# A change to a kernel

A Trainium2 kernel in raw Bass. Each change is traced through the code before it is run; then its result is given, and at the end why.

## The inputs

The reference program's inputs, by name, type and shape:

~~~text
x: float32 [8, 256, 512]
pos_BxS: int32 [8, 256]
cond_2048: float32 [8, 512]
mask_1x1xSxS_ff0: float32 [1, 1, 256, 256]
L0_cond_ln1_w: float32 [512]
L0_cond_ln1_tw: float32 [512, 512]
L0_cond_ln2_w: float32 [512]
L0_cond_ln2_tw: float32 [512, 512]
L0_cond_Wq: float32 [512, 512]
L0_cond_Wk: float32 [64, 512]
L0_cond_Wv: float32 [64, 512]
L0_cond_Wo: float32 [512, 512]
L0_cond_Wg: float32 [2048, 512]
L0_cond_Wu: float32 [2048, 512]
L0_cond_Wd: float32 [512, 2048]
L1_cond_Wqkv: float32 [1536, 512]
L1_cond_q_bias: float32 [512]
L1_cond_v_bias: float32 [512]
L1_cond_scale_mul_log: float32 [1, 16, 1, 1]
L1_cond_Wproj: float32 [512, 512]
L1_cond_bproj: float32 [512]
L1_cond_Wada: float32 [3072, 512]
L1_cond_bada: float32 [3072]
L1_cond_Wfc1: float32 [2048, 512]
L1_cond_bfc1: float32 [2048]
L1_cond_Wfc2: float32 [512, 2048]
L1_cond_bfc2: float32 [512]
L2_cond_W_ada: float32 [1024, 512]
L2_cond_b_ada: float32 [1024]
L2_cond_Wq: float32 [512, 512]
L2_cond_Wkd: float32 [128, 512]
L2_cond_Wku: float32 [128, 128]
L2_cond_Wvu: float32 [128, 128]
L2_cond_Wo: float32 [512, 512]
L3_cond_W1: float32 [8, 64, 256]
L3_cond_b1: float32 [8, 256]
L3_cond_W2: float32 [8, 256, 64]
L3_cond_b2: float32 [8, 64]
L3_cond_emb_W: float32 [512, 1024]
L3_cond_emb_b: float32 [1024]
L3_cond_ln_g: float32 [512]
L3_cond_ln_b: float32 [512]
L3_cond_out_W: float32 [512, 512]
L3_cond_out_b: float32 [512]
~~~

## The kernel

This version passes the check below. Parts that the changes do not touch are left out, as marked.

~~~python
import math
from contextlib import ExitStack
import concourse.bass as bass
import numpy as np
from concourse import mybir
F32 = mybir.dt.float32
F32R = mybir.dt.float32r
I32 = mybir.dt.int32
ACT = mybir.ActivationFunctionType
ALU = mybir.AluOpType
AX = mybir.AxisListType.X
TOK = 2048
NB = 4
ADA_TILES = 48
COLS = {}
def _cols():
    at = 0
    for name, n in (("ln1_w", 4), ("ln2_w", 4), ("bada1", 24), ("bproj", 4), ("q_bias", 4), ("bfc1", 16),
                    ("bfc2", 4), ("bada2", 8), ("emb_b", 8), ("ln_g", 4), ("ln_b", 4), ("out_b", 4),
                    ("b1", 16), ("b2", 4), ("sml", 4), ("invf", 1), ("eps6", 1), ("eps5", 1)):
        COLS[name] = at
        at += n
    return at
NCOL = _cols()
UNIT = 2048
class Queue:
    def __init__(self, sem):
        self.sem, self.n, self.items, self.seen = sem, 0, [], {}
    def wait(self, *tokens):
        for t in tokens:
            if t is None:
                continue
            if isinstance(t, list):
                self.wait(*t)
                continue
            sem, value = t
            if self.seen.get(id(sem), 0) < value:
                self.seen[id(sem)] = value
                self.items.append((None, sem, value))
    def __call__(self, fn, *tokens):
        self.wait(*tokens)
        self.n += 1
        self.items.append((fn, self.sem, 1))
        return (self.sem, self.n)
    def quiet(self, fn, *tokens):
        self.wait(*tokens)
        self.items.append((fn, None, 0))
    def dma(self, fn, sem, count, *tokens):
        self.wait(*tokens)
        self.items.append((fn, sem, 16))
        return (sem, 16 * count)
    def run(self, eng):
        for fn, sem, value in self.items:
            if fn is None:
                eng.wait_ge(sem, value)
            else:
                ins = fn(eng)
                if sem is not None:
                    ins.then_inc(sem, value)
class Ring:
    def __init__(self, bufs):
        self.bufs, self.free, self.at = bufs, [[] for _ in bufs], 0
    def take(self):
        n = len(self.bufs)
        idle = [i for i in range(n) if self.free[(self.at + i) % n] is not None]
        assert idle, "all in use"
        k = (self.at + idle[0]) % n
        self.at = (k + 1) % n
        free, self.free[k] = self.free[k], None
        return k, self.bufs[k], free
def halves(ap):
    return ap.rearrange("p (b s) -> p b s", b=2)
def program(nc, xT, pos, condT, biasd, cols, vbrow, consts, tab2, wpack, adaw, out):
    ctx = ExitStack()
    with ctx:
        def sb(name, shape, dt=F32, st=ctx):
            return st.enter_context(nc.sbuf_tensor(name, shape, dt))
        def sem(name):
            return ctx.enter_context(nc.semaphore(name))
        P, A, D, G, S = (Queue(sem(n)) for n in ("s_pe", "s_act", "s_dve", "s_pool", "s_sp"))
        X = sb("X", [128, 4, TOK])
        W = sb("W", [128, 4, 2, UNIT], F32R)
        ST = sb("ST", [128, 2, 512])
        T = sb("T", [128, 2, 512])
        MEAN = sb("MEAN", [128, 512])
        RSTD = sb("RSTD", [128, 512])
        FB = sb("FB", [128, 3, 512])
        ident = sb("ident", [128, 128])
        ones = sb("ones", [128, 128])
        bd32 = sb("bd32", [128, 128])
        rotm = sb("rotm", [128, 2, 128])
        CV = sb("CV", [128, NCOL])
        ADA = sb("ADA", [128, ADA_TILES, 8])
        CT = sb("CT", [128, 2, 4, 8])
        GB = sb("GB", [128, 4, 8])
        SM = sb("SM", [128, 4])
        NM = sb("NM", [128, 4, 12])
        R4 = sb("R4", [128, 8])
        R16 = sb("R16", [128, 2, 2, 16])
        mhalf = sb("mhalf", [128, 16])
        banks = [ctx.enter_context(nc.psum_tensor(f"B{i}", [128, 512], F32)) for i in range(8)]
        SP = Ring(banks[0:4])
        TP = Ring(banks[4:6])
        DP = Ring(banks[6:8])
        F = Ring([FB[:, i, :] for i in range(3)])
        NMR = Ring([NM[:, i, :] for i in range(4)])
        def col(name, i=0):
            return CV[:, COLS[name] + i:COLS[name] + i + 1]
        s_c, s_x, s_o = sem("s_c"), sem("s_x"), sem("s_o")
        nconst = [0]
        def const(dst, src):
            nconst[0] += 1
            return S.dma(lambda e: e.dma_start(dst, src), s_c, nconst[0])
        const(ident[:, :], consts[0])
        const(bd32[:, :], consts[1])
        const(rotm[:, 0, :], consts[2])
        const(rotm[:, 1, :], consts[3])
        const(CV[:, :], cols)
        T_CONST = const(CT[:, 0, :, :], condT)
        xload = []
        for n in range(NB):
            sx = sem(f"s_x{n}")
            xload.append(S.dma(lambda e, n=n: e.dma_start(X[:, :, 512 * n:512 * n + 512], xT[:, :, 512 * n:512 * n + 512]),
                               sx, 1))
        G(lambda e: e.memset(mhalf[:, :], -0.5))
        T_ONES = G(lambda e: e.memset(ones[:, :], 1.0))
        T_SILU = A(lambda e: e.activation(CT[:, 1, :, :], CT[:, 0, :, :], ACT.Silu), T_CONST)
        for q in (P, A, D, G):
            q.wait(T_CONST, T_ONES)
        s_st = [sem("s_st0"), sem("s_st1")]
        st_n = [0, 0]
        stage = Ring([ST[:, i, :] for i in range(2)])
        wready, wfree = {}, [None] * 4
        def stage_load(src):
            k, buf, free = stage.take()
            st_n[k] += 1
            return k, buf, S.dma(lambda e: e.dma_start(buf, src), s_st[k], st_n[k], *free)
        def load(u, pieces=4):
            s = u % 4
            for p in range(pieces):
                k, buf, t = stage_load(wpack[:, u * UNIT + 512 * p:u * UNIT + 512 * p + 512])
                hi, lo = (W[:, s, i, 512 * p:512 * p + 512] for i in (0, 1))
                th = G(lambda e, hi=hi, buf=buf: e.tensor_scalar(hi, buf, 1.0, 0.0, ALU.mult, ALU.add), t, wfree[s])
                tl = G(lambda e, hi=hi, lo=lo, buf=buf: e.tensor_tensor(lo, buf, hi.bitcast(F32), ALU.subtract), th)
                stage.free[k] = [tl]
            wready[u] = tl
        def wv(u, off, k, n, c0, c1):
            a = off + k * n
            return tuple(W[:, u % 4, i, a + c0:a + c1] for i in (0, 1))
        ada_tok = {}
        def ada(j):
            k, buf, t = stage_load(adaw[:, 512 * j:512 * j + 512])
            kb, bank, free = DP.take()
            which = 1 if (8 <= j < 32 or j >= 40) else 0
            for c in range(4):
# ... lines 156 to 171 left out
            ada_tok[j] = td
        def product(bank, parts, x_w_ready, n=512, closes=True):
            P.wait(*x_w_ready)
            last = len(parts) - 1
            for i, (w, x) in enumerate(parts):
                P.quiet(lambda e, w=w, x=x, i=i: e.matmul(bank, w[0], x[0], start=(i == 0), stop=False))
                P.quiet(lambda e, w=w, x=x: e.matmul(bank, w[0], x[1], start=False, stop=False))
                fn = lambda e, w=w, x=x, i=i: e.matmul(bank, w[1], x[0], start=False, stop=(i == last))
                if i < last:
                    P.quiet(fn)
            return P(fn)
        def split(hi, lo, src, ready, ehi=None, elo=None):
            if ehi is A:
                th = A(lambda e: e.activation(hi, src, ACT.Copy), *ready)
            else:
                th = D(lambda e: e.tensor_copy(hi, src), *ready)
            q = elo or D
            tl = q(lambda e: e.tensor_tensor(lo, src, hi.bitcast(F32), ALU.subtract), th, *ready)
            return [th, tl]
        norm_free = {"T0": [], "T1": [], "MEAN": [], "RSTD": [], "R4": []}
        def total(ready):
            k, bank, free = DP.take()
            tp = P(lambda e: e.matmul(bank[:, :], ones[:, :], T[:, 0, :], start=True, stop=True), *ready, *free)
            return k, bank, tp
        def norm_stats(src, ready, centred, eps):
# ... lines 197 to 224 left out
            k, bank, free = DP.take()
            P.wait(prev, *free)
            for m in range(4):
                tp = P(lambda e, m=m, bank=bank: e.matmul(bank[:, m:m + 1], T[:, 0, 128 * m:128 * m + 128], ones[:, 0:1],
# ... lines 229 to 235 left out
            k, bank, free = DP.take()
            P.wait(t, *free)
            for m in range(4):
                tp = P(lambda e, m=m, bank=bank: e.matmul(
# ... lines 240 to 246 left out
        def norm_final(src, hdst, n, scale_j, shift_j, free, toks, act=None):
            tr, tm = norm_free["stats"]
            for c in range(4):
# ... lines 250 to 255 left out
                if shift_j is None:
                    for b in range(2):
                        sc = ADA[:, scale_j + c, 2 * n + b:2 * n + b + 1]
                        h = slice(256 * b, 256 * b + 256)
                        t2 = D(lambda e, f=f, s=s, sc=sc, h=h: e.scalar_tensor_tensor(
                            f[:, h], s[:, h], sc, RSTD[:, h], ALU.mult, ALU.mult), t, *ff)
                    tl = [t2]
                else:
                    t = D(lambda e, f=f, s=s: e.tensor_tensor(f, s, RSTD[:, :], ALU.mult), t, *ff)
                    for b in range(2):
                        sc = ADA[:, scale_j + c, 2 * n + b:2 * n + b + 1]
                        sh = ADA[:, shift_j + c, 2 * n + b:2 * n + b + 1]
                        h = slice(256 * b, 256 * b + 256)
                        t2 = A(lambda e, f=f, sc=sc, sh=sh, h=h: e.activation(
                            f[:, h], f[:, h], act or ACT.Identity, bias=sh, scale=sc), t)
                    tl = [t2]
                hi, lo = hdst(c)
                sp = split(hi, lo, f, tl + free, None, G)
                F.free[k] = sp
                toks += sp
                norm_free["MEAN"] = norm_free["RSTD"] = toks[-2:]
                yield
        def run(steps):
            for _ in steps:
                pass
        def xs(n):
            return lambda c: X[:, c, 512 * n:512 * n + 512]
        xready = [[xload[n]] for n in range(NB)]
        def attention(L, u0, hfree0, prefetch, hook):
            st = ExitStack()
            nh = 2 if L == 0 else 4
            hd = 64 if L == 0 else 32
            with st:
                H = sb(f"H_{L}", [128, 2, 4, 512], F32R, st)
                Q = sb(f"Q_{L}", [128, 2, 2, 512], F32R, st)
                KB = sb(f"KB_{L}", [128, 2, 2, nh, 256], F32R, st)
                CX = sb(f"CX_{L}", [128, 2, 4, 512], F32R, st)
                KH = sb(f"KH_{L}", [128, 2, 512], F32R, st)
                V = sb(f"V_{L}", [128, 2, 4, 128], F32, st)
                SS = sb(f"SS_{L}", [128, 3, nh, 256], F32, st)
                PT = sb(f"PT_{L}", [128, 2, 2, nh, 128], F32, st)
                TB = sb(f"TB_{L}", [128, 2, 512], F32, st)
            CK = W[:, (u0 + 1) % 4, :, 1024:1536]
            eps = 1e-5 if L == 2 else 1e-6
            scale_j = {0: 0, 1: 16, 2: 32}[L]
            shift_j = {0: None, 1: 24, 2: 36}[L]
            hfree, hready = list(hfree0), {}
            def nstats(n):
                return norm_stats(xs(n), xready[n], L > 0, eps)
            def nfinal(n):
                for c in range(4):
                    for q in (A, D):
                        q.wait(ada_tok[scale_j + c], ada_tok[shift_j + c] if shift_j is not None else None)
                hready[n] = []
                yield from norm_final(xs(n), lambda c: (H[:, 0, c, :], H[:, 1, c, :]), n, scale_j, shift_j,
                                      list(hfree), hready[n])
            run(nstats(0))
            run(nfinal(0))
            yield
            barrier = [(q.sem, q.n) for q in (P, A, D, G)]
            for q in (P, A, D, G, S):
                q.wait(*barrier)
            tz = G(lambda e: e.memset(KB[:, :, :, :, :].rearrange("p a b c d -> p (a b c d)").bitcast(F32), 0.0))
            s_tb = sem(f"s_tb{L}")
            ttb = None
            if L == 1:
                S.dma(lambda e: e.dma_start(TB[:, 0, :].rearrange("p (a k) -> p a k", a=2),
                                            biasd.rearrange("(a p) k -> p a k", p=128)), s_tb, 1)
                ttb = S.dma(lambda e: e.dma_start(TB[:, 1, :], vbrow), s_tb, 2)
            if L == 2:
                S.dma(lambda e: e.dma_start(TB[:, 0, :], tab2[0]), s_tb, 1)
                ttb = S.dma(lambda e: e.dma_start(TB[:, 1, :], tab2[1]), s_tb, 2)
            tab = {"ready": [ttb], "free": []}
            npos = [0]
            def trig(n):
                kf, f, ff = F.take()
                npos[0] += 1
                t = S.dma(lambda e: e.dma_start(f.bitcast(I32),
                                                pos[0:1, 512 * n:512 * n + 512].broadcast_to([128, 512])),
                          s_tb, npos[0], *ff)
                kg, g, gf = F.take()
                t = D(lambda e: e.tensor_copy(g, f.bitcast(I32)), t, *gf)
                t = D(lambda e: e.tensor_scalar(g, g, col("invf"), None, ALU.mult), t)
                big = 12582912.0
                t = D(lambda e: e.tensor_scalar(f, g, 1.0 / (2 * math.pi), big, ALU.mult, ALU.add), t)
                t = D(lambda e: e.tensor_scalar(f, f, big, None, ALU.subtract), t)
                for c in TWO_PI:
                    t = D(lambda e, c=c: e.scalar_tensor_tensor(g, f, -c, g, ALU.mult, ALU.add), t)
                t1 = D(lambda e: e.tensor_scalar(f, g, PI, -PI, ALU.min, ALU.max), t)
                ts = A(lambda e: e.activation(TB[:, 1, :], f, ACT.Sin), t1, *tab["free"])
                t = D(lambda e: e.tensor_scalar(g, g, math.pi / 2, None, ALU.add), t)
                t = D(lambda e: e.tensor_scalar(f, g, PI, -2 * math.pi, ALU.is_gt, ALU.mult), t, ts)
                t = D(lambda e: e.tensor_tensor(g, g, f, ALU.add), t)
                t = D(lambda e: e.tensor_scalar(g, g, PI, -PI, ALU.min, ALU.max), t)
                tc = A(lambda e: e.activation(TB[:, 0, :], g, ACT.Sin), t)
                F.free[kf], F.free[kg] = [t, ts], [tc]
                tab["ready"] = [ts, tc]
            qslot = Ring([Q[:, i, :, :] for i in range(2)])
            vslot = Ring([V[:, i, :, :] for i in range(2)])
            kbfree = [[tz], [tz]]
            qr, vr, kr = {}, {}, [None, None]
            khfree, khr = [], [None]
            r16free = [[], []]
            hp = [(H[:, 0, c, :], H[:, 1, c, :]) for c in range(4)]
            def rope(bank, tp, kb):
                kf, f, ff = F.take()
                tf = A(lambda e: e.activation(f, bank[:, :], ACT.Copy), tp, *ff)
                DP.free[kb] = [tf]
                k2, b2, fr2 = DP.take()
                t2 = P(lambda e: e.matmul(b2[:, :], rotm[:, 0 if L == 0 else 1, :], f, start=True, stop=True), tf, *fr2)
                kg, g, gf = F.take()
                if L == 0:
                    cos, sin = halves(TB[:, 0, :]), halves(TB[:, 1, :])
                else:
                    cos, sin = (TB[:, 0, 256 * x:256 * x + 256].unsqueeze(1).broadcast_to([128, 2, 256]) for x in (0, 1))
                td = D(lambda e: e.tensor_tensor(halves(g), halves(b2[:, :]), sin, ALU.mult), t2, *tab["ready"], *gf)
                DP.free[k2] = [td]
                tc = G(lambda e: e.tensor_tensor(halves(f), halves(f), cos, ALU.mult), t2, *tab["ready"])
                t = D(lambda e: e.tensor_tensor(f, f, g, ALU.add), td, tc)
                F.free[kg] = [t]
                tab["free"] = [td, tc]
                return kf, f, t
            def unit_norm(bank, tp, kb, bias, smc, x):
                kf, f, ff = F.take()
                kg, g, gf = F.take()
                if bias is None:
                    tf = A(lambda e: e.activation(f, bank[:, :], ACT.Copy), tp, *ff)
                    tg = A(lambda e: e.activation(g, bank[:, :], ACT.Square), *gf)
                else:
                    tf = A(lambda e: e.activation(f, bank[:, :], ACT.Identity, bias=bias), tp, *ff)
                    tg = A(lambda e: e.activation(g, bank[:, :], ACT.Square, bias=bias), *gf)
                DP.free[kb] = [tf, tg]
                k2, b2, fr2 = DP.take()
                P.wait(tg, *fr2)
                for m in range(4):
                    t2 = P(lambda e, m=m: e.matmul(b2[:, 4 * m:4 * m + 4], g[:, 128 * m:128 * m + 128],
                                                   bd32[:, 0:128:32], start=True, stop=True))
                r0, r1 = R16[:, x, 0, :], R16[:, x, 1, :]
                td = D(lambda e: e.tensor_scalar(r0, b2[:, 0:16], 1e-24, None, ALU.max), t2, *r16free[x])
                DP.free[k2] = [td]
                tg = G(lambda e: e.tensor_tensor(r1, r0, mhalf[:, :], ALU.pow), td, *r16free[x])
                r16free[x] = [A(lambda e: e.activation(g.rearrange("p (a d) -> p a d", d=32),
                                                       r1.unsqueeze(2).broadcast_to([128, 16, 32]), ACT.Copy), tg, t2)]
                yield
                k3, b3, fr3 = DP.take()
                P.wait(*r16free[x], *fr3)
                for m in range(4):
                    t3 = P(lambda e, m=m: e.matmul(b3[:, 128 * m:128 * m + 128],
                                                   g[:, 128 * m:128 * m + 128], ident[:, :], start=True, stop=True))
                F.free[kg] = [t3]
                t = D(lambda e: e.scalar_tensor_tensor(f, f, smc, b3[:, :], ALU.mult, ALU.mult), t3, tf, T_SM)
                DP.free[k3] = [t]
                yield kf, f, t
            def dense(n, unit, off, ncols, c0, c1):
                kb, bank, free = DP.take()
                tp = product(bank[:, :], [(wv(unit, off, c, ncols, c0, c1), hp[c]) for c in range(4)],
                             [wready[unit], *hready[n], *free])
                return kb, bank, tp
            s_kb = [sem(f"s_kb{L}{i}") for i in range(2)]
            nkb = [0, 0]
            def fill(b):
                for x in range(nh):
                    p = slice(hd * x, hd * x + hd)
                    nkb[b] += 1
                    t = S.dma(lambda e, p=p, x=x: e.dma_start(
                    KB[p, b, :, x, :].bitcast(F32), KH[p, :, 256 * b:256 * b + 256].bitcast(F32)),
                              s_kb[b], nkb[b], *kbfree[b], *khr[0])
                kr[b] = [t]
                khfree.append(t)
            def piece_q(n, t):
                kb, bank, tp = dense(n, u0, 0, 512, 128 * t, 128 * t + 128)
                if L == 1:
                    un = unit_norm(bank, tp, kb, col("q_bias", t), SM[:, t:t + 1], 0)
                    next(un)
                    yield
                    kf, f, tq = next(un)
                else:
                    kf, f, tq = rope(bank, tp, kb)
                ks, q, qf = qslot.take()
                tk = split(q[:, 0, :], q[:, 1, :], f, [tq, *qf], None, G)
                F.free[kf] = tk
                qr[n, t] = (ks, q, tk)
            def piece_k(n, t):
                if L == 1:
                    kb, bank, tp = dense(n, u0 + 1, 0, 512, 128 * t, 128 * t + 128)
                    un = unit_norm(bank, tp, kb, None, 1.0, 1)
                    next(un)
                    yield
                    kf, f, tq = next(un)
                elif L == 0:
                    kb, bank, tp = dense(n, u0 + 1, 0, 128, 0, 128)
                    kf, f, tq = rope(bank, tp, kb)
                else:
                    kb, bank, tp = dense(n, u0 + 1, 0, 128, 0, 128)
                    tk = split(CK[:, 0, :], CK[:, 1, :], bank[:, :], [tp, *ckfree], A)
                    DP.free[kb] = tk
                    ckr[0] = tk
                    yield
                    kb, bank, free = DP.take()
                    tp = product(bank[:, :], [(wv(u0 + 1, 512, 0, 128, 0, 128), (CK[:, 0, :], CK[:, 1, :]))],
                                 [*tk, *free])
                    kf, f, tq = rope(bank, tp, kb)
                khr[0] = split(KH[:, 0, :], KH[:, 1, :], f, [tq, *khfree], None, G)
                khfree.clear()
                F.free[kf] = khr[0]
            def piece_v(n, t):
                kb, bank, free = DP.take()
                vc = 64 if L == 0 else 128
                for m in range(4):
                    dst = bank[:, m * vc:m * vc + vc]
                    tk = slice(128 * m, 128 * m + 128)
                    if L == 2:
                        parts = [((CK[:, 0, tk], CK[:, 1, tk]), wv(u0 + 1, 640, 0, 128, 0, 128))]
                        tp = product(dst, parts, [*ckr[0], *free])
                        ckfree[:] = [tp]
                    else:
                        w = [wv(u0 + 1, 512, c, 64, 0, 64) if L == 0 else
                             wv(u0 + 2, 0, c, 512, 128 * t, 128 * t + 128) for c in range(4)]
                        parts = [((H[:, 0, c, tk], H[:, 1, c, tk]), w[c]) for c in range(4)]
                        tp = product(dst, parts, [wready[u0 + 1 if L == 0 else u0 + 2], *hready[n], *free])
                ks, v, vf = vslot.take()
                vs = bank[:, 0:4 * vc].rearrange("p (m d) -> p m d", m=4)
                if L == 1:
                    vb = TB[:, 1, 128 * t:128 * t + 128].unsqueeze(1).broadcast_to([128, 4, 128])
                    tv = D(lambda e: e.tensor_tensor(v, vs, vb, ALU.add), tp, ttb, *vf)
                else:
                    tv = A(lambda e: e.activation(v[:, :, 0:vc], vs, ACT.Copy), tp, *vf)
                DP.free[kb] = [tv]
                vr[n, t] = (ks, v, tv)
            ckfree, ckr = [], [None]
            sslot = Ring([SS[:, i, :, :] for i in range(3)])
            sr = {}
            sc = {0: 0.125, 1: 1.0, 2: 1.0 / math.sqrt(32.0)}[L]
            def unit(i):
                return i // 8, (i // 2) % 4, i % 2
            def keys(qt):
                return 128 if L == 2 and qt == 0 else 256
            def scores(i, qt):
                n, t, b = unit(i)
                ks, q, tq = qr[n, t]
                w = keys(qt)
                per = 512 // w
                qs = slice(256 * b + 128 * qt, 256 * b + 128 * qt + 128)
                srcs, tps, bks = [], [], []
                for j in range(nh // per):
                    kb, bank, free = SP.take()
                    bks.append(kb)
                    kk = [KB[:, b, x, per * j:per * j + per, 0:w] for x in (0, 1)]
                    tps.append(product(bank[:, :].rearrange("p (h k) -> p h k", h=per),
                                       [((q[:, 0, qs], q[:, 1, qs]), kk)], [*kr[b], *tq, *free]))
                    srcs += [bank[:, w * x:w * x + w] for x in range(per)]
                if qt == 1:
                    kbfree[b] = [tps[-1]]
                    if b == 1:
                        qslot.free[ks] = [tps[-1]]
                k3, s, sf = sslot.take()
                kn, nm, nf = NMR.take()
                if L == 0:
                    tm = D(lambda e: e.reduce_max(nm[:, 0:2], bank[:, :].rearrange("p (h k) -> p h k", h=2), AX),
                           tps[-1], *nf)
                else:
                    bias = TB[:, 0, 256 * qt:256 * qt + w] if L == 1 else TB[:, 1, 256 * qt:256 * qt + w]
                    for h in range(nh):
                        tm = D(lambda e, h=h: e.tensor_tensor_reduce(
                            out=s[:, h, 0:w], in0=srcs[h], in1=bias, scale=1.0, scalar=-3.0e38, op0=ALU.add,
                            op1=ALU.max, accum_out=nm[:, h:h + 1]), tps[h // per], ttb, *sf, *nf)
                    for kb in bks:
                        SP.free[kb] = [tm]
                tn = D(lambda e: e.tensor_scalar(nm[:, 4:4 + nh], nm[:, 0:nh], -sc, None, ALU.mult), tm)
                for h in range(nh):
                    src = srcs[h] if L == 0 else s[:, h, 0:w]
                    te = A(lambda e, h=h, src=src: e.activation(s[:, h, 0:w], src, ACT.Exp, bias=nm[:, 4 + h:5 + h],
                                                               scale=sc, accum_out=nm[:, 8 + h:9 + h]), tn, *sf)
                if L == 0:
                    for kb in bks:
                        SP.free[kb] = [te]
                return k3, s, kn, nm, te
            def normalise(i, qt, state):
                k3, s, kn, nm, te = state
                w = keys(qt)
                tr = D(lambda e: e.reciprocal(nm[:, 0:nh], nm[:, 8:8 + nh]), te)
                for h in range(nh):
                    tg = G(lambda e, h=h: e.tensor_scalar(s[:, h, 0:w], s[:, h, 0:w], nm[:, h:h + 1], 1.0,
                                                          ALU.mult, ALU.mult), tr)
                NMR.free[kn] = [tg]
                sr[i, qt] = (k3, s, tg)
            pslot = Ring([PT[:, i, :, :, :] for i in range(2)])
            pr = {}
            def turn(i, qt):
# ... lines 545 to 548 left out
                per = 4 // nh
                P.wait(ts)
                for k0 in range(0, kts, per):
                    kb, bank, free = TP.take()
                    P.wait(*free)
                    for x in range(per):
                        for h in range(nh):
# ... lines 556 to 568 left out
            def values(i, qt):
                n, t, b = unit(i)
                kv, v, tv = vr[n, t if L == 1 else 0]
                kb, bank, free = DP.take()
                kp, p, toks = pr[i, qt]
                kts = keys(qt) // 128
                P.wait(tv, *free, *toks)
                for kt in range(kts):
                    for h in range(nh):
                        vcol = slice(0, 64) if L == 0 else slice(32 * h, 32 * h + 32)
                        tp = P(lambda e, h=h, vcol=vcol, kt=kt: e.matmul(
                            bank[hd * h:hd * h + hd, 0:128], v[:, 2 * b + kt, vcol], p[:, kt, h, :],
                            start=(kt == 0), stop=(kt == kts - 1)))
                pslot.free[kp] = [tp]
                if b == 1 and qt == 1 and (L == 1 or t == 3):
                    vslot.free[kv] = [tp]
                o = slice(256 * b + 128 * qt, 256 * b + 128 * qt + 128)
                tk = split(CX[:, 0, t, o], CX[:, 1, t, o], bank[:, 0:128], [tp, *cxfree], A)
                DP.free[kb] = tk
                cxr.setdefault(n, []).extend(tk)
            uo = u0 + (3 if L == 1 else 2)
            def outp(n, m):
                kb, bank, free = DP.take()
                tp = product(bank[:, :], [(wv(uo, 0, c, 512, 128 * m, 128 * m + 128), (CX[:, 0, c, :], CX[:, 1, c, :]))
                                          for c in range(4)], [wready[uo], *cxr[n], *free])
                xb = X[:, m, 512 * n:512 * n + 512]
                if L == 1:
                    kf, f, ff = F.take()
                    for b in range(2):
                        h = slice(256 * b, 256 * b + 256)
                        g = ADA[:, 8 + m, 2 * n + b:2 * n + b + 1]
                        t = D(lambda e, h=h, g=g: e.tensor_scalar(
                            f[:, h], bank[:, h], col("bproj", m), g, ALU.add, ALU.mult), tp, ada_tok[8 + m], *ff)
                    DP.free[kb] = [t]
                    t = G(lambda e: e.tensor_tensor(xb, xb, f, ALU.add), t)
                    F.free[kf] = [t]
                else:
                    t = D(lambda e: e.tensor_tensor(xb, xb, bank[:, :], ALU.add), tp)
                    DP.free[kb] = [t]
                xready[n] = xready[n] + [t]
                cxfree[:] = [tp]
            todo = {}
            def at(h, fn):
                todo.setdefault(h, []).append(fn)
            def steps(gen, hs):
                for h in hs[:-1]:
                    at(h, lambda: next(gen, None))
                at(hs[-1], lambda: run(gen))
            for n in range(NB):
                for t in range(4):
                    s4 = 4 * (4 * n + t) - 6
                    if s4 < -2:
                        continue
                    if L == 1:
                        steps(piece_q(n, t), [s4, s4 + 1])
                        steps(piece_k(n, t), [s4 + 1, s4 + 2])
                        at(s4 + 2, lambda n=n, t=t: piece_v(n, t))
                    else:
                        steps(piece_q(n, t), [s4])
                        if t == 0:
                            steps(piece_k(n, t), [s4, s4 + 1])
                            at(s4 + 2, lambda n=n, t=t: piece_v(n, t))
                    if L == 1 or t == 0:
                        at(s4 + (2 if L == 1 else 1), lambda: fill(0))
                        at(s4 + 3, lambda: fill(1))
                if n + 1 < NB:
                    steps(nstats(n + 1), [16 * n + x for x in (1, 3, 4, 5, 6)])
                    last = 16 * n + (8 if L == 1 else 6)
                    at(last, lambda: hfree.__setitem__(slice(None), [(P.sem, P.n)]))
                    steps(nfinal(n + 1), [last, last, last + 1, last + 1])
                    if L == 0:
                        at(last + 1, lambda n=n: trig(n + 1))
                    for m in range(4):
                        at(16 * n + 16 + (m // 2) / 2, lambda n=n, m=m: outp(n, m))
            for h, units in prefetch.items():
                for u in units:
                    def pre(u=u):
                        wfree[u % 4] = (P.sem, P.n)
                        load(u)
                    at(h, pre)
            at(58, lambda: hook([(P.sem, P.n)]) if hook else None)
            if L == 0:
                trig(0)
            run(piece_q(0, 0))
            run(piece_k(0, 0))
            piece_v(0, 0)
            fill(0)
            fill(1)
            for h in range(-2, 64):
                if h + 2 < 64:
                    ij = divmod(h + 2, 2)
                    state = scores(*ij)
                for fn in todo.get(h - 0.5, []):
                    fn()
                if h >= 1:
                    values(*divmod(h - 1, 2))
                if h >= 0:
                    turn(*divmod(h, 2))
                for fn in todo.get(h, []):
                    fn()
                if h + 2 < 64:
                    normalise(*ij, state)
            values(31, 1)
            for m in range(4):
                outp(3, m)
            wfree[uo % 4] = (P.sem, P.n)
            yield
        def mlp(L, u0, hfree0, hook):
            st = ExitStack()
            with st:
                H = sb(f"HM_{L}", [128, NB, 2, 4, 512], F32R, st)
                GG = sb(f"GG_{L}", [128, 2, 2, 2, 512], F32R, st)
            scale_j = {0: 4, 1: 20}[L]
            shift_j = {0: None, 1: 28}[L]
            hready = {}
            def norm(n):
                yield from norm_stats(xs(n), xready[n], L > 0, 1e-6)
                for c in range(4):
                    for q in (A, D):
                        q.wait(ada_tok[scale_j + c], ada_tok[shift_j + c] if shift_j is not None else None)
                hready[n] = []
                yield from norm_final(xs(n), lambda c: (H[:, n, 0, c, :], H[:, n, 1, c, :]), n,
                                      scale_j, shift_j, hfree0 if n == 0 else [], hready[n])
            run(norm(0))
            yield -1
            barrier = [(q.sem, q.n) for q in (P, A, D, G)]
            for q in (P, A, D, G, S):
                q.wait(*barrier)
            gslot = Ring([GG[:, i, :, :, :] for i in range(2)])
            gr = {}
            def units(c):
                if L == 0:
                    g = u0 + (c // 2) * 3 + (0 if c % 2 == 0 else 2)
                    return (g, 0), (u0 + (c // 2) * 3 + 1, 1024 * (c % 2))
                return (u0 + c, 0), (u0 + c, 1024)
            def done(k):
                seen = set()
                for c, n in order[k + 1:]:
                    seen |= {units(c)[0][0], units(c)[1][0]}
                c, n = order[k]
                return sorted({units(c)[0][0], units(c)[1][0]} - seen)
            def up(k):
                c, n = order[k]
# ... lines 712 to 766 left out
            if L == 1:
                for m in range(4):
                    T_GB = D(lambda e, m=m: e.tensor_scalar(GB[:, m, :], ADA[:, 12 + m, :], col("bfc2", m), None, ALU.mult),
# ... lines 770 to 784 left out
        def tail(u0, hfree0):
            st = ExitStack()
            with st:
                XH = sb("XH", [128, 2, 4, 512], F32R, st)
                HH = sb("HH", [128, 2, 2, 4, 512], F32R, st)
                Z = sb("Z", [128, 2, 4, 512], F32R, st)
                Y = sb("Y", [128, 4, 512], F32, st)
# ... lines 792 to 799 left out
            def xsplit(n):
                toks = []
                for c in range(4):
                    toks.append(split(XH[:, 0, c, :], XH[:, 1, c, :], xs(n)(c), [*xready[n], *xhfree], A, G))
                xhr[n] = toks
# ... lines 805 to 824 left out
                def second(t):
                    kh, h, ht = hs[t]
                    kb, bank, free = DP.take()
                    tp = product(bank[:, :], [(wv(u0 + 1, 512 * t, m, 128, 0, 128), (h[:, 0, m, :], h[:, 1, m, :]))
                                              for m in range(4)], [wready[u0 + 1], *ht, *free])
                    hslot.free[kh] = [tp]
                    ty = A(lambda e: e.activation(Y[:, t, :], bank[:, :], ACT.Identity, bias=col("b2", t)), tp, *yfree)
                    DP.free[kb] = [ty]
                    toks.append(ty)
# ... lines 834 to 839 left out
            def znorm(n):
                yield from norm_stats(lambda c: Y[:, c, :], yr[n], True, 1e-5)
                A.wait(*tg)
                zr[n] = []
                yield from norm_final(lambda c: Y[:, c, :], lambda c: (Z[:, 0, c, :], Z[:, 1, c, :]), n, 40, 44,
                                      list(zfree), zr[n], ACT.Silu)
                yfree[:] = zr[n]
            def last(n):
                for m in range(4):
                    kb, bank, free = TP.take()
                    tp = product(bank[:, :], [(wv(u0 + 2, 0, c, 512, 128 * m, 128 * m + 128), (Z[:, 0, c, :], Z[:, 1, c, :]))
                                              for c in range(4)], [wready[u0 + 2], *zr[n], *free])
                    xb = X[:, m, 512 * n:512 * n + 512]
                    t = D(lambda e, xb=xb, bank=bank, m=m: e.scalar_tensor_tensor(
                        xb, bank[:, :], col("out_b", m), xb, ALU.add, ALU.add), tp, *xready[n])
                    TP.free[kb] = [t]
                    nout[0] += 1
                    S.dma(lambda e, xb=xb, m=m: e.dma_start(out[:, m, 512 * n:512 * n + 512], xb), s_o, nout[0], t)
                zfree[:] = [tp]
            nout = [0]
            xsplit(0)
            yield
            barrier = [(q.sem, q.n) for q in (P, A, D, G)]
            for q in (P, A, D, G, S):
                q.wait(*barrier)
            groups(0)
            for n in range(NB):
# ... lines 867 to 869 left out
                if n + 1 < NB:
                    groups(n + 1)
                last(n)
            S.wait((s_o, 16 * nout[0]))
            yield
        T_SM0 = D(lambda e: e.tensor_scalar(SM[:, :], CV[:, COLS["sml"]:COLS["sml"] + 4], math.log(100.0), None, ALU.min))
        T_SM = A(lambda e: e.activation(SM[:, :], SM[:, :], ACT.Exp), T_SM0)
        for j in range(4):
# ... lines 878 to 884 left out
        phases = {}
        def early(name, make):
            def hook(free):
                phases[name] = make(free)
                next(phases[name])
            return hook
        first = attention(0, 0, [], {54: [4], 56: [5]}, early("mlp0", lambda free: mlp(0, 3, free, hook_a1)))
        hook_a1 = early("att1", lambda free: attention(1, 15, free, {54: [19], 55: [20], 56: [21]}, hook_m1))
        hook_m1 = early("mlp1", lambda free: mlp(1, 19, free, hook_a2))
        hook_a2 = early("att2", lambda free: attention(2, 27, free, {50: [32], 54: [31]}, hook_t))
        hook_t = early("tail", lambda free: tail(30, free))
        next(first)
        next(first)
        load(6)
        nxt, jn = 7, 8
        ready = {3: None}
        for k in phases["mlp0"]:
            if jn < 40:
                ada(jn)
                jn += 1
            while nxt < 19 and _last_use(0, nxt - 4, k):
                load(nxt)
                nxt += 1
        next(phases["att1"])
        load(22)
        nxt = 23
        for k in phases["mlp1"]:
# ... lines 912 to 914 left out
            if k >= 4 and jn < 48:
                ada(jn)
                jn += 1
        next(phases["att2"])
        next(phases["tail"])
        block = ctx.enter_context(nc.Block())
        @block.sync
        def _(eng):
            S.run(eng)
        @block.gpsimd
        def _(eng):
            G.run(eng)
        @block.scalar
        def _(eng):
            A.run(eng)
        @block.vector
        def _(eng):
            D.run(eng)
        @block.tensor
        def _(eng):
            P.run(eng)
def _last_use(L, u, k):
    if L == 0:
        g, w = divmod(u - 3, 3)
        c = 2 * g + (0 if w == 0 else 1)
    else:
        c = u - 19
    return k >= {0: 5, 1: 7}.get(c, 4 * c + 3)
PI = 3.1415925
# ... lines 944 to 946 left out
TWO_PI = (_c1, _c2, _c3)
def _rows(w):
    k = w.shape[0] // 128
    return np.ascontiguousarray(w.reshape(k, 128, w.shape[1]).transpose(1, 0, 2).reshape(128, -1))
def _vec(v):
    return np.ascontiguousarray(v.reshape(-1, 128).T)
def kernel(**inputs):
# ... lines 954 to 958 left out
    def unit(*parts):
        u = np.concatenate(parts, axis=1)
        if u.shape[1] < UNIT:
            u = np.concatenate([u, np.zeros((128, UNIT - u.shape[1]), f)], axis=1)
        units.append(u)
    unit(_rows(g["L0_cond_Wq"].T))
    wk = g["L0_cond_Wk"].T
    unit(_rows(np.concatenate([wk, wk], axis=1)), _rows(g["L0_cond_Wv"].T))
# ... lines 967 to 987 left out
    unit(_rows(g["L2_cond_Wo"][:, heads].T))
    gw1 = np.zeros((4, 128, 512), f)
    gw2 = np.zeros((4, 4, 128, 128), f)
    for e in range(8):
        t, r = divmod(e, 2)
# ... lines 993 to 997 left out
    unit(_rows(g["L3_cond_out_W"]))
    wpack = np.ascontiguousarray(np.concatenate(units, axis=1))
    ada = np.concatenate([g["L0_cond_ln1_tw"].T, g["L0_cond_ln2_tw"].T, g["L1_cond_Wada"].T, g["L2_cond_W_ada"].T,
                          g["L3_cond_emb_W"]], axis=1)
    adaw = np.ascontiguousarray(ada.reshape(4, 128, ADA_TILES, 128).transpose(1, 2, 0, 3).reshape(128, -1))
    rep = np.repeat(g["L1_cond_scale_mul_log"].reshape(16), 32)
    inv = (1.0 / 10000.0 ** (np.arange(0, 64, 2, dtype=np.float64) / 64)).astype(f)
    cols = np.concatenate([
        _vec(g["L0_cond_ln1_w"]), _vec(g["L0_cond_ln2_w"]), _vec(g["L1_cond_bada"]), _vec(g["L1_cond_bproj"]),
        _vec(g["L1_cond_q_bias"]), _vec(g["L1_cond_bfc1"]), _vec(g["L1_cond_bfc2"]), _vec(g["L2_cond_b_ada"]),
        _vec(g["L3_cond_emb_b"]), _vec(g["L3_cond_ln_g"]), _vec(g["L3_cond_ln_b"]), _vec(g["L3_cond_out_b"]),
        _vec(g["L3_cond_b1"].reshape(-1)), _vec(g["L3_cond_b2"].reshape(-1)), _vec(rep),
        np.tile(inv, 4)[:, None], np.full((128, 1), 1e-6, f), np.full((128, 1), 1e-5, f)], axis=1)
    consts = np.zeros((4, 128, 128), f)
    consts[0] = np.eye(128)
    for i in range(0, 128, 32):
        consts[1, i:i + 32, i:i + 32] = 1.0
    for z, half in ((2, 32), (3, 16)):
        for m in range(128):
            if m % (2 * half) < half:
                consts[z, m + half, m] = -1.0
            else:
                consts[z, m - half, m] = 1.0
    i = np.arange(256)
    ok = ((np.abs(i[None] - i[:, None]) <= 64) | (i[None] % 64 == 0)) & (i[None] // 128 <= i[:, None] // 128)
    mask = np.where(ok, 0.0, -1e30).astype(f)
    fr = 1.0 / 10000.0 ** (np.arange(0, 32, 2, dtype=np.float64) / 32)
    ang = np.tile(fr.astype(f), 8)[:, None].astype(f) * np.arange(256, dtype=f)[None]
    ang = ang.astype(np.float64)
    tab2 = np.stack([np.concatenate([np.cos(ang), np.sin(ang)], axis=1),
                     np.concatenate([mask[0:128], mask[128:256]], axis=1)]).astype(f)
    arrays = {
        "xT": np.ascontiguousarray(g["x"].reshape(TOK, 4, 128).transpose(2, 1, 0)),
# ... lines 1031 to 1034 left out
        "vbrow": np.ascontiguousarray(np.broadcast_to(g["L1_cond_v_bias"][None], (128, 512))),
        "consts": consts, "tab2": tab2, "wpack": wpack, "adaw": adaw,
    }
    nc = bacc.Bacc("TRN2", target_bir_lowering=False, num_devices=1)
    aps = [nc.dram_tensor(f"in_{k}", a.shape, mybir.dt.from_np(a.dtype), kind="ExternalInput").ap()
           for k, a in arrays.items()]
    o = nc.dram_tensor("out_xT", (128, 4, TOK), F32, kind="ExternalOutput").ap()
    program(nc, *aps, o)
    r = run_bass_kernel_spmd(nc, [{f"in_{k}": a for k, a in arrays.items()}], core_ids=[0])
    y = r.results[0]["out_xT"]
    return np.ascontiguousarray(y.transpose(2, 1, 0)).reshape(8, 256, 512)
~~~

## The check

Each version is built for the chip and then run in the instruction-level simulator with its race detector on. The run must end, and the outputs must be finite and agree with the reference within bounds. A version can fail by a data race, a semaphore race, a deadlock, NaN or inf, wrong values, a read of memory that it has not written, or a refusal by the build. The simulator fills memory that was never written with NaN and refuses most reads of bytes that still belong to an earlier tile.

## Change 1, to the kernel above

~~~diff
--- before.py
+++ after.py
@@ -17,7 +17,7 @@
     at = 0
     for name, n in (("ln1_w", 4), ("ln2_w", 4), ("bada1", 24), ("bproj", 4), ("q_bias", 4), ("bfc1", 16),
                     ("bfc2", 4), ("bada2", 8), ("emb_b", 8), ("ln_g", 4), ("ln_b", 4), ("out_b", 4),
-                    ("b1", 16), ("b2", 4), ("sml", 4), ("invf", 1), ("eps6", 1), ("eps5", 1)):
+                    ("b1", 16), ("b2", 4), ("sml", 4), ("invf", 1), ("head", 4)):
         COLS[name] = at
         at += n
     return at
@@ -87,12 +87,9 @@
         FB = sb("FB", [128, 3, 512])
         ident = sb("ident", [128, 128])
         ones = sb("ones", [128, 128])
-        bd32 = sb("bd32", [128, 128])
-        rotm = sb("rotm", [128, 2, 128])
         CV = sb("CV", [128, NCOL])
         ADA = sb("ADA", [128, ADA_TILES, 8])
         CT = sb("CT", [128, 2, 4, 8])
-        GB = sb("GB", [128, 4, 8])
         SM = sb("SM", [128, 4])
         NM = sb("NM", [128, 4, 12])
         R4 = sb("R4", [128, 8])
@@ -100,8 +97,7 @@
         mhalf = sb("mhalf", [128, 16])
         banks = [ctx.enter_context(nc.psum_tensor(f"B{i}", [128, 512], F32)) for i in range(8)]
         SP = Ring(banks[0:4])
-        TP = Ring(banks[4:6])
-        DP = Ring(banks[6:8])
+        TP = DP = Ring(banks[4:8])
         F = Ring([FB[:, i, :] for i in range(3)])
         NMR = Ring([NM[:, i, :] for i in range(4)])
         def col(name, i=0):
@@ -112,9 +108,6 @@
             nconst[0] += 1
             return S.dma(lambda e: e.dma_start(dst, src), s_c, nconst[0])
         const(ident[:, :], consts[0])
-        const(bd32[:, :], consts[1])
-        const(rotm[:, 0, :], consts[2])
-        const(rotm[:, 1, :], consts[3])
         const(CV[:, :], cols)
         T_CONST = const(CT[:, 0, :, :], condT)
         xload = []
@@ -295,6 +288,8 @@
                 SS = sb(f"SS_{L}", [128, 3, nh, 256], F32, st)
                 PT = sb(f"PT_{L}", [128, 2, 2, nh, 128], F32, st)
                 TB = sb(f"TB_{L}", [128, 2, 512], F32, st)
+                rotm = sb(f"rotm_{L}", [128, 128], F32, st) if L != 1 else None
+                F4 = sb(f"F4_{L}", [128, 512], F32, st) if L == 1 else None
             CK = W[:, (u0 + 1) % 4, :, 1024:1536]
             eps = 1e-5 if L == 2 else 1e-6
             scale_j = {0: 0, 1: 16, 2: 32}[L]
@@ -315,6 +310,9 @@
             barrier = [(q.sem, q.n) for q in (P, A, D, G)]
             for q in (P, A, D, G, S):
                 q.wait(*barrier)
+            if L == 1:
+                F.bufs.append(F4[:, :])
+                F.free.append([])
             tz = G(lambda e: e.memset(KB[:, :, :, :, :].rearrange("p a b c d -> p (a b c d)").bitcast(F32), 0.0))
             s_tb = sem(f"s_tb{L}")
             ttb = None
@@ -325,6 +323,9 @@
             if L == 2:
                 S.dma(lambda e: e.dma_start(TB[:, 0, :], tab2[0]), s_tb, 1)
                 ttb = S.dma(lambda e: e.dma_start(TB[:, 1, :], tab2[1]), s_tb, 2)
+            if L != 1:
+                trm = S.dma(lambda e: e.dma_start(rotm[:, :], consts[1 if L == 0 else 2]), sem(f"s_rm{L}"), 1)
+                P.wait(trm)
             tab = {"ready": [ttb], "free": []}
             npos = [0]
             def trig(n):
@@ -361,8 +362,9 @@
                 kf, f, ff = F.take()
                 tf = A(lambda e: e.activation(f, bank[:, :], ACT.Copy), tp, *ff)
                 DP.free[kb] = [tf]
+                yield
                 k2, b2, fr2 = DP.take()
-                t2 = P(lambda e: e.matmul(b2[:, :], rotm[:, 0 if L == 0 else 1, :], f, start=True, stop=True), tf, *fr2)
+                t2 = P(lambda e: e.matmul(b2[:, :], rotm[:, :], f, start=True, stop=True), tf, *fr2)
                 kg, g, gf = F.take()
                 if L == 0:
                     cos, sin = halves(TB[:, 0, :]), halves(TB[:, 1, :])
@@ -374,7 +376,7 @@
                 t = D(lambda e: e.tensor_tensor(f, f, g, ALU.add), td, tc)
                 F.free[kg] = [t]
                 tab["free"] = [td, tc]
-                return kf, f, t
+                yield kf, f, t
             def unit_norm(bank, tp, kb, bias, smc, x):
                 kf, f, ff = F.take()
                 kg, g, gf = F.take()
@@ -385,11 +387,12 @@
                     tf = A(lambda e: e.activation(f, bank[:, :], ACT.Identity, bias=bias), tp, *ff)
                     tg = A(lambda e: e.activation(g, bank[:, :], ACT.Square, bias=bias), *gf)
                 DP.free[kb] = [tf, tg]
+                yield
                 k2, b2, fr2 = DP.take()
                 P.wait(tg, *fr2)
                 for m in range(4):
                     t2 = P(lambda e, m=m: e.matmul(b2[:, 4 * m:4 * m + 4], g[:, 128 * m:128 * m + 128],
-                                                   bd32[:, 0:128:32], start=True, stop=True))
+                                                   CV[:, COLS["head"]:COLS["head"] + 4], start=True, stop=True))
                 r0, r1 = R16[:, x, 0, :], R16[:, x, 1, :]
                 td = D(lambda e: e.tensor_scalar(r0, b2[:, 0:16], 1e-24, None, ALU.max), t2, *r16free[x])
                 DP.free[k2] = [td]
@@ -428,9 +431,14 @@
                     un = unit_norm(bank, tp, kb, col("q_bias", t), SM[:, t:t + 1], 0)
                     next(un)
                     yield
+                    next(un)
+                    yield
                     kf, f, tq = next(un)
                 else:
-                    kf, f, tq = rope(bank, tp, kb)
+                    ro = rope(bank, tp, kb)
+                    next(ro)
+                    yield
+                    kf, f, tq = next(ro)
                 ks, q, qf = qslot.take()
                 tk = split(q[:, 0, :], q[:, 1, :], f, [tq, *qf], None, G)
                 F.free[kf] = tk
@@ -441,10 +449,15 @@
                     un = unit_norm(bank, tp, kb, None, 1.0, 1)
                     next(un)
                     yield
+                    next(un)
+                    yield
                     kf, f, tq = next(un)
                 elif L == 0:
                     kb, bank, tp = dense(n, u0 + 1, 0, 128, 0, 128)
-                    kf, f, tq = rope(bank, tp, kb)
+                    ro = rope(bank, tp, kb)
+                    next(ro)
+                    yield
+                    kf, f, tq = next(ro)
                 else:
                     kb, bank, tp = dense(n, u0 + 1, 0, 128, 0, 128)
                     tk = split(CK[:, 0, :], CK[:, 1, :], bank[:, :], [tp, *ckfree], A)
@@ -454,7 +467,10 @@
                     kb, bank, free = DP.take()
                     tp = product(bank[:, :], [(wv(u0 + 1, 512, 0, 128, 0, 128), (CK[:, 0, :], CK[:, 1, :]))],
                                  [*tk, *free])
-                    kf, f, tq = rope(bank, tp, kb)
+                    ro = rope(bank, tp, kb)
+                    next(ro)
+                    yield
+                    kf, f, tq = next(ro)
                 khr[0] = split(KH[:, 0, :], KH[:, 1, :], f, [tq, *khfree], None, G)
                 khfree.clear()
                 F.free[kf] = khr[0]
@@ -620,20 +636,25 @@
                     if s4 < -2:
                         continue
                     if L == 1:
-                        steps(piece_q(n, t), [s4, s4 + 1])
-                        steps(piece_k(n, t), [s4 + 1, s4 + 2])
+                        steps(piece_q(n, t), [s4 - 0.5, s4, s4 + 1])
+                        steps(piece_k(n, t), [s4 + 0.5, s4 + 1, s4 + 2])
                         at(s4 + 2, lambda n=n, t=t: piece_v(n, t))
+                    elif L == 0:
+                        steps(piece_q(n, t), [s4 - 0.5, s4])
+                        if t == 0:
+                            steps(piece_k(n, t), [s4 + 0.5, s4 + 1])
+                            at(s4 + 2, lambda n=n, t=t: piece_v(n, t))
                     else:
-                        steps(piece_q(n, t), [s4])
+                        steps(piece_q(n, t), [s4 + 0.5, s4 + 1])
                         if t == 0:
-                            steps(piece_k(n, t), [s4, s4 + 1])
+                            steps(piece_k(n, t), [s4 - 0.5, s4, s4 + 1])
                             at(s4 + 2, lambda n=n, t=t: piece_v(n, t))
                     if L == 1 or t == 0:
                         at(s4 + (2 if L == 1 else 1), lambda: fill(0))
                         at(s4 + 3, lambda: fill(1))
                 if n + 1 < NB:
                     steps(nstats(n + 1), [16 * n + x for x in (1, 3, 4, 5, 6)])
-                    last = 16 * n + (8 if L == 1 else 6)
+                    last = 16 * n + {0: 6, 1: 8, 2: 7}[L]
                     at(last, lambda: hfree.__setitem__(slice(None), [(P.sem, P.n)]))
                     steps(nfinal(n + 1), [last, last, last + 1, last + 1])
                     if L == 0:
@@ -655,11 +676,11 @@
             fill(0)
             fill(1)
             for h in range(-2, 64):
+                for fn in todo.get(h - 0.5, []):
+                    fn()
                 if h + 2 < 64:
                     ij = divmod(h + 2, 2)
                     state = scores(*ij)
-                for fn in todo.get(h - 0.5, []):
-                    fn()
                 if h >= 1:
                     values(*divmod(h - 1, 2))
                 if h >= 0:
@@ -672,12 +693,17 @@
             for m in range(4):
                 outp(3, m)
             wfree[uo % 4] = (P.sem, P.n)
+            if L == 1:
+                F.bufs.pop()
+                assert F.free.pop() is not None
+                F.at %= 3
             yield
         def mlp(L, u0, hfree0, hook):
             st = ExitStack()
             with st:
                 H = sb(f"HM_{L}", [128, NB, 2, 4, 512], F32R, st)
                 GG = sb(f"GG_{L}", [128, 2, 2, 2, 512], F32R, st)
+                GB = sb(f"GB_{L}", [128, 4, 8], F32, st)
             scale_j = {0: 4, 1: 20}[L]
             shift_j = {0: None, 1: 28}[L]
             hready = {}
@@ -891,7 +917,7 @@
         first = attention(0, 0, [], {54: [4], 56: [5]}, early("mlp0", lambda free: mlp(0, 3, free, hook_a1)))
         hook_a1 = early("att1", lambda free: attention(1, 15, free, {54: [19], 55: [20], 56: [21]}, hook_m1))
         hook_m1 = early("mlp1", lambda free: mlp(1, 19, free, hook_a2))
-        hook_a2 = early("att2", lambda free: attention(2, 27, free, {50: [32], 54: [31]}, hook_t))
+        hook_a2 = early("att2", lambda free: attention(2, 27, free, {50: [32], 55: [31]}, hook_t))
         hook_t = early("tail", lambda free: tail(30, free))
         next(first)
         next(first)
@@ -1007,12 +1033,10 @@
         _vec(g["L1_cond_q_bias"]), _vec(g["L1_cond_bfc1"]), _vec(g["L1_cond_bfc2"]), _vec(g["L2_cond_b_ada"]),
         _vec(g["L3_cond_emb_b"]), _vec(g["L3_cond_ln_g"]), _vec(g["L3_cond_ln_b"]), _vec(g["L3_cond_out_b"]),
         _vec(g["L3_cond_b1"].reshape(-1)), _vec(g["L3_cond_b2"].reshape(-1)), _vec(rep),
-        np.tile(inv, 4)[:, None], np.full((128, 1), 1e-6, f), np.full((128, 1), 1e-5, f)], axis=1)
-    consts = np.zeros((4, 128, 128), f)
+        np.tile(inv, 4)[:, None], np.repeat(np.eye(4, dtype=f), 32, axis=0)], axis=1)
+    consts = np.zeros((3, 128, 128), f)
     consts[0] = np.eye(128)
-    for i in range(0, 128, 32):
-        consts[1, i:i + 32, i:i + 32] = 1.0
-    for z, half in ((2, 32), (3, 16)):
+    for z, half in ((1, 32), (2, 16)):
         for m in range(128):
             if m % (2 * half) < half:
                 consts[z, m + half, m] = -1.0
~~~

### Trace

1. The diff in order, without judgement.
 - COLS: `eps6` and `eps5` (2 columns) go, `head` (4 columns) comes.
 - Fixed SBUF: `bd32`, `rotm` and `GB` go.
 - PSUM: `TP` and `DP` become one Ring over banks 4 to 7.
 - Constants: three loads fewer on `s_c`.
 - Attention: new `rotm_L` (L 0 and 2) and `F4_1`; `F4` is appended to ring `F` after the barrier; new semaphore `s_rm{L}`, with `P.wait(trm)`.
 - `rope` becomes a generator with one inner yield; `unit_norm` gains a yield and reads `head`.
 - `piece_q` and `piece_k` gain yields, and the `steps` keys change.
 - `last` is 7 for L 2; the half-step todo moves ahead of `scores`.
 - `F4` is popped at the end of attention 1; `GB` is allocated in `mlp`; unit 31 loads at 55; host arrays follow.

2. Columns. The widths sum to 112 through `sml`, plus 1 for `invf` and 4 for `head`: 117. The host concatenation ends with `np.tile(inv, 4)[:, None]` and `np.repeat(np.eye(4), 32, axis=0)`, shape [128, 4]. Entry [p, j] is 1 exactly when p // 32 == j, which is what `bd32[:, 0:128:32]` held. No printed line reads `eps6` or `eps5`. `norm_stats` is partly left out, so its use of `eps` is not visible.

3. Constants. `nconst` reaches 3, and `T_CONST` is (s_c, 48), the full count of all three loads. The Trainium skill's DMA page says that only the full count proves the data landed, and 48 is that count. `consts[1]` has half 32 and `consts[2]` half 16; `consts[1 if L == 0 else 2]` selects the same matrices as before.

4. Is `rotm_L` written before it is read, and after its bytes are idle? S waits for `barrier` before the DMA, and the load has its own semaphore with value 16. `P.wait(trm)` precedes every later tensor instruction of the phase, and only P reads it.

5. Space is near the limit in attention 1, so it is added up.
 - Large fixed buffers: X 32768, W 65536, ST 4096, T 4096, MEAN 2048, RSTD 2048, FB 6144, ident 512, ones 512: 117760.
 - Small ones: CV 468, ADA 1536, CT 256, SM 16, NM 192, R4 32, R16 256, mhalf 64: 2820. Total 120580.
 - Phase: H 16384, Q 8192, KB 16384, CX 16384, KH 4096, V 4096, SS 12288, PT 8192, TB 4096, F4 2048: 92160.
 - Sum 212740. The Trainium skill's SBUF page gives about 208 KiB usable, 212992. The slack is 252 bytes, before alignment of CV and SM (28 more if rounded to 32) and any builder constants. The old kernel needed 212348. It fits by the printed numbers, narrowly. `mlp` needs 81920 + 128, which is smaller.

6. Can ring `F` be empty at a take in L 1? With s = s4, q takes two buffers at the beginning of iteration s and releases both at the end of s+1. Piece k takes two at the beginning of s+1 and releases them at the end of s+2. During s+1 all four are held. s is 2 mod 4, so the full interval lies in iterations that are 3 mod 4. `outp` runs at keys 16n+16 and 16n+16.5: the first meets k's two and takes a third. The second is at the beginning of iteration 16n+17, where nothing is held. `nfinal` runs at 16n+8, after k and v, and at 16n+9. At key 16n+3, `nstats` was registered after q's last stage, so two are free there. No printed take finds the ring full.

7. L 0 and 2 with three buffers. In L 2, k takes one at the end of s, q takes one at the beginning of s+1, and q's last stage takes the third and frees two; then k takes its second. `nfinal` at 16n+7 follows q's last stage in the same list. In L 0, q spans s-0.5 to s, and `trig` at 16n+7 finds all three released.

8. Stage counts. L 1 `piece_q` does next, yield, next, yield, next, and gets `kf, f, tq` on the third: three keys. L 2 `piece_k` has the CK split, then rope's first half, then its second: three keys. `steps` runs the rest at the last key, and the full `run` in the prologue works as well. The first trip, s4 = -2, has key -2.5; the loop begins at h = -2 and now looks up -2.5 first.

9. Is H overwritten too early? In L 2 the last dense for tile n is at 16n+6.5, the beginning of iteration 16n+7. `hfree` takes `P.n` at the end of that iteration, which covers it. In L 0 it is 5.5 against 6; in L 1 v runs at 16n+8, registered before the `hfree` entry. The next tile's first dense is at 16n+9.5, after `nfinal` finishes at 16n+9 at the latest.

10. Weights. Unit 31 goes to slot 3, which holds unit 27 (L 2's q). The last q dense is at key 54.5, in iteration 55; load 31 at the end of 55 takes a `P.n` that includes it. Loading at 54 would have been too early. Unit 32 at 50 covers CK, last read by v at 44. L 1: 53.5 against 54, 54.5 against 55, v at 56 registered before load 21. L 0: 53.5 against 54.

11. Readiness after moving the todo. Scores of piece j begin at h = s+4; q is ready by s+1 and `fill(1)` is at s+3, after scores set `kbfree[1]` in that iteration. The late `outp` pair at 16n+16.5 runs before `values` of index 16n+16 overwrites CX, as before. `qslot` frees piece j-2 at iteration s-1, before the take.

12. PSUM. Each bank still carries its own release tokens, and `free` is waited for before its first matmul. `rope` and `unit_norm` set `DP.free[kb]` before yielding, so no bank is held there. `turn`, `norm_stats` and `mlp` are partly left out; the joined ring has as many banks as the two had.

13. F4 at the end. The early mlp 1 norm may use F4 inside attention 1, whose bytes at 88 KiB lie away from HM's first 16 KiB. The pop drops its tokens, but mlp 1's barrier takes the counters of P, A, D and G before HM tile 1, GG or GB is written. `F.at %= 3` removes index 3. `GB` is written in mlp after that barrier. Every token names an instruction emitted earlier, so no wait cycle forms.

14. Weighing. No fault was met. The riskiest new access is F4 with its bytes reused in mlp 1, closed by `q.wait(*barrier)`. The remaining risks are the 252-byte slack and the unseen users of `eps6`, `eps5`, `GB` or `bd32`. The forecast is that the version passes.

Verdict before the run: it passes the check (chance of passing: 84 in 100).

### Result

The version passed the check.

## Why change 1 passed

A near version failed with a data race:

~~~text
RaceCondition: Single-core race (core 0)
WRITE(W) without proper synchronization with prior op READ(W) which is PE instruction #9920, but this WRITE is only synchronized with PE instructions through #9918.
Prior Instruction I-23590 :  PE Matmult out=[dt.float32@B6_set:[[512, 128], [1, 512]]] in=[dt.float32r@H_2_set+2048:[[4096, 128], [1, 512]], dt.float32r@W_set+12672:[[16384, 128], [1, 128]]] start_tensor_calc=False stop_tensor_calc=False tile_size=(128, 128) tile_position=(0, 0) 
[cut]
~~~

From that version to this one:

~~~diff
--- before.py
+++ after.py
@@ -918,5 +918,5 @@
         hook_a1 = early("att1", lambda free: attention(1, 15, free, {54: [19], 55: [20], 56: [21]}, hook_m1))
         hook_m1 = early("mlp1", lambda free: mlp(1, 19, free, hook_a2))
-        hook_a2 = early("att2", lambda free: attention(2, 27, free, {50: [32], 54: [31]}, hook_t))
+        hook_a2 = early("att2", lambda free: attention(2, 27, free, {50: [32], 55: [31]}, hook_t))
         hook_t = early("tail", lambda free: tail(30, free))
         next(first)
~~~

The weak point is the reload of W slot 3 in attention 2. Unit 31 replaces unit 27, since 31 % 4 = 27 % 4 = 3, and unit 27 holds the query weights. For L 2 the change runs `steps(piece_q(n, t), [s4 + 0.5, s4 + 1])`. The last piece has n = 3, t = 3 and s4 = 54, so its dense product is queued by key 54.5, at the start of iteration 55. `pre` records `wfree[u % 4] = (P.sem, P.n)` when it runs, and that token covers only products already queued. With `55: [31]`, `pre` runs at the end of iteration 55, after that product.

With `54: [31]` the token is taken before it. The message fits exactly. `W_set+12672` is slot 3 at 12288 plus 384, the hi columns of t = 3, c = 0. `H_2_set+2048` is the lo half of c = 0, so PE #9920 is `e.matmul(bank, w[0], x[1], ...)` of this product. The write was ordered only through #9918. The excerpt cuts off the writer; it is likely the first `hi` write of `load(31)`. The passing kernel before the change ran this dense product at key 54, registered ahead of `pre`, which protected it. The deciding rule comes from the code: a counter token covers only earlier queue entries.

On a chip. No chip run of this version is shown, and a pass in the simulator leaves that open.

The trace in hindsight. The forecast was right. Step 10 decided it: it set the dense product at 54.5 against the load at 55 and said that 54 "would have been too early", which the near version's race confirms. Step 14 is false where it names F4 "with its bytes reused in mlp 1": in allocation order F4 starts at byte 90112 of the phase, while `mlp` takes 65536 + 16384 + 128 = 82048. The sums of step 5 recount correctly. The pass settles the 252-byte slack for this build, and shows no fault from the unseen users of `eps6`, `eps5`, `GB` or `bd32`. Steps 2, 12 and 14 left doubts on left-out lines.

To carry over. When a change moves the last reader of a buffer to a later schedule key, check that every release token taken from a running counter, such as `(P.sem, P.n)`, is still taken after that reader is queued.
